# A change to a kernel

A Trainium2 kernel in raw Bass for eight cores. Each change is traced through the code before it is run; then its result is given, and at the end why.

## The inputs

From the reference program:

~~~python
kernel_name = 'mk_seq_preln_d1_jaxref_1024_ed0070'
def setup_inputs(seed: int = 0):
    np.random.seed(seed)
    _w = jnp.asarray
    def _L0_attn_setup():
        import jax, jax.numpy as jnp
        import numpy as np
        NUM_HEADS = 16
        USE_MASKING = True
        NEG_INF = -1000000000.0
        key = jax.random.key(seed)
        k1, k2 = jax.random.split(key)
        B, S, D = (2, 2048, 1024)
        x = jax.random.normal(k1, (B, S, D), dtype=jnp.float32)
        qkv_weights = jax.random.normal(k2, (D, 3 * D), dtype=jnp.float32) * (1.0 / np.sqrt(D))
        return {'x': x, 'qkv_weights': qkv_weights}
    _L0_attn_in = _L0_attn_setup()
    def _L0_ffn_setup():
        import jax, jax.numpy as jnp
        import numpy as np
        B, S, H = (2, 1024, 1024)
        DFF = 2048
        E = 8
        TOPK = 2
        def _expert_ffn(x, w1, b1, w2, b2, wg, bg, w3, b3):
            x1 = jnp.einsum('bsh,hf->bsf', x, w1) + b1
            x2 = jnp.einsum('bsh,hf->bsf', x, w2) + b2
            z = x1 * x2
            s = jax.nn.silu(jnp.einsum('bsf,fg->bsg', z, wg) + bg)
            return jnp.einsum('bsg,gh->bsh', s, w3) + b3
        key = jax.random.key(seed)
        ks = jax.random.split(key, 12)
        sc = 0.02
        return {'x': jax.random.normal(ks[0], (B, S, H), jnp.float32), 'gate_w': jax.random.normal(ks[1], (H, E), jnp.float32) * sc, 'gate_b': jnp.zeros((E,), jnp.float32), 'w1': jax.random.normal(ks[2], (E, H, DFF), jnp.float32) * sc, 'b1': jnp.zeros((E, DFF), jnp.float32), 'w2': jax.random.normal(ks[3], (E, H, DFF), jnp.float32) * sc, 'b2': jnp.zeros((E, DFF), jnp.float32), 'wg': jax.random.normal(ks[4], (E, DFF, DFF), jnp.float32) * sc, 'bg': jnp.zeros((E, DFF), jnp.float32), 'w3': jax.random.normal(ks[5], (E, DFF, H), jnp.float32) * sc, 'b3': jnp.zeros((E, H), jnp.float32)}
    _L0_ffn_in = _L0_ffn_setup()
    _d = {
        "L0_attn_x": _L0_attn_in["x"],
        "L0_attn_qkv_weights": _L0_attn_in["qkv_weights"],
        "L0_ffn_gate_w": _L0_ffn_in["gate_w"],
        "L0_ffn_gate_b": _L0_ffn_in["gate_b"],
        "L0_ffn_w1": _L0_ffn_in["w1"],
        "L0_ffn_b1": _L0_ffn_in["b1"],
        "L0_ffn_w2": _L0_ffn_in["w2"],
        "L0_ffn_b2": _L0_ffn_in["b2"],
        "L0_ffn_wg": _L0_ffn_in["wg"],
        "L0_ffn_bg": _L0_ffn_in["bg"],
        "L0_ffn_w3": _L0_ffn_in["w3"],
        "L0_ffn_b3": _L0_ffn_in["b3"],
    }
    _x0 = _d["L0_attn_x"]
    _d["L0_attn_x"] = jax.random.normal(jax.random.fold_in(jax.random.key(seed), 1), (4, 4096, 1024), dtype=_x0.dtype)
    del _x0
    return _d
~~~

## The kernel

This version passes the check below. Parts that the changes do not touch are left out, as marked.

~~~python
import numpy as np
import ml_dtypes
import collections
from contextlib import ExitStack
import concourse.bass as bass
import concourse.mybir as mybir
from concourse.bass_utils import run_bass_kernel_spmd
F32 = mybir.dt.float32
BF16 = mybir.dt.bfloat16
I32 = mybir.dt.int32
AF = mybir.ActivationFunctionType
ALU = mybir.AluOpType
AX = mybir.AxisListType
B, S, D = 4, 4096, 1024
NH, DH = 16, 64
E, DFF = 8, 2048
NT = 16
NT_SEQ = 32
HC = 8
FC = DFF // 128
GC = DFF // 128
NEG = -1.0e9
NHP = NH // 2
NPB = 6
PLAG = 3
def attention_order():
    ev = []
    def put(time, kind, hp, a, h=0, b=0):
        ev.append((time, len(ev), kind, hp, a, h, b))
    for p2 in range(NHP // 2):
        for m in range(16):
            put(2 * p2 - 1.4 + 1.3 * m / 16, "K", 2 * p2, m)
            put(2 * p2 - 0.45 + 1.35 * m / 16 if p2 else m / 32, "V", 2 * p2, m)
    for hp in range(NHP):
        for c in range(4):
            for h in range(2):
                put(hp - 0.42 + 0.05 * (2 * c + h) if hp else -0.05, "Q", hp, c, h)
        area = 0
        for i in range(NT):
# ... lines 40 to 63 left out
    order, ring, count = [], [None] * 3, collections.Counter()
    n = 0
    for _, _, kind, hp, a, h, b in ev:
# ... lines 67 to 75 left out
ORDER = attention_order()
TAKEN = {"K": "a_k", "Q": "a_q", "V": "v_v", "M": "v_m", "T": "v_t", "S": "a_p", "X": "v_x"}
TB = 256
NTT = TB // 128
CAP = 2048 // TB
NBLK = 4096 // TB + E - 1
NCH = 20
CHUNK = 4096
CST = {}
_o = 0
for _n, _w in (("iota8", 8), ("kT", CAP), ("tri", 64), ("ib", NBLK), ("icp", NCH), ("pcol", 1)):
    CST[_n] = (_o, _o + _w)
    _o += _w
NCST = _o
SEMS = (
    "g_qkv", "g_gate", "g_ones", "g_vones", "q_const", "v_self",
    "v_var", "a_sd", "v_nb", "a_xn", "p_tr", "v_xT", "v_add", "a_sq",
    "p_k", "a_k0", "a_k", "p_q", "a_q", "p_v", "v_v", "p_m", "v_m", "v_nm", "p_t", "v_t",
    "p_s", "a_p", "p_pv", "a_oc", "p_x", "v_x",
    "q_x2d", "q_zero", "v_lg", "v_top", "a_sig", "v_oh", "p_rank", "v_idx",
    "g_xd", "q_xr", "p_xt", "v_xT2", "p_g", "g_cast",
    "p_a2", "p_a", "a_x2", "v_z", "p_b", "a_s", "p_c", "v_y", "v_out", "q_out",
)
def build_program():
    nc = bass.Bass("TRN2", target_bir_lowering=False)
    din = {}
    din["x_seq"] = nc.dram_tensor("x_seq", [NT_SEQ, 128, D], F32, kind="ExternalInput").ap()
    din["wq"] = nc.dram_tensor("wq", [NHP * 128, 2 * D], F32, kind="ExternalInput").ap()
    din["wk"] = nc.dram_tensor("wk", [NHP // 2 * 128, 2 * D], F32, kind="ExternalInput").ap()
    din["wv"] = nc.dram_tensor("wv", [NHP // 2 * 128, 2 * D], F32, kind="ExternalInput").ap()
    din["gate_w"] = nc.dram_tensor("gate_w", [D, E], F32, kind="ExternalInput").ap()
    din["gate_b"] = nc.dram_tensor("gate_b", [1, E], F32, kind="ExternalInput").ap()
    din["wtab"] = nc.dram_tensor("wtab", [E * NCH * 128, CHUNK], F32, kind="ExternalInput").ap()
    din["btab"] = nc.dram_tensor("btab", [E * 128, 48], F32, kind="ExternalInput").ap()
    din["b3"] = nc.dram_tensor("b3", [E, D], F32, kind="ExternalInput").ap()
    din["cst"] = nc.dram_tensor("cst", [128, NCST], F32, kind="ExternalInput").ap()
    din["cbf"] = nc.dram_tensor("cbf", [128, 7 * 128], BF16, kind="ExternalInput").ap()
    din["ident_f"] = nc.dram_tensor("ident_f", [128, 128], F32, kind="ExternalInput").ap()
    out_hbm = nc.dram_tensor("out", [NT, 128, D], F32, kind="ExternalOutput").ap()
    scr = {}
    scr["wq"] = nc.dram_tensor("scr_wq", [NHP * 128, 2 * D], BF16, kind="Internal").ap()
    scr["wk"] = nc.dram_tensor("scr_wk", [NHP // 2 * 128, 2 * D], BF16, kind="Internal").ap()
    scr["wv"] = nc.dram_tensor("scr_wv", [NHP // 2 * 128, 2 * D], BF16, kind="Internal").ap()
    scr["att"] = nc.dram_tensor("scr_att", [NT, 128, D], F32, kind="Internal").ap()
    scr["w"] = nc.dram_tensor("scr_w", [E * NCH * 128, CHUNK], BF16, kind="Internal").ap()
    scr["b3"] = nc.dram_tensor("scr_b3", [E, D], BF16, kind="Internal").ap()
    scr["x2"] = nc.dram_tensor("scr_x2", [NT, 128, D], F32, kind="Internal").ap()
    scr["xd"] = nc.dram_tensor("scr_xd", [NBLK * TB, D], BF16, kind="Internal").ap()
    scr["y"] = nc.dram_tensor("scr_y", [NBLK * TB, D], F32, kind="Internal").ap()
    with ExitStack() as ctx:
        sb = lambda n, s_, dt: ctx.enter_context(nc.sbuf_tensor(n, s_, dt))
        sm = {n: ctx.enter_context(nc.semaphore(n)) for n in SEMS}
        xst_sem = [ctx.enter_context(nc.semaphore(f"q_xst{j}")) for j in range(8)]
        wq_sem, wk_sem, wv_sem = (ctx.enter_context(nc.semaphore(f"q_w{j}")) for j in "qkv")
        att_sem = [ctx.enter_context(nc.semaphore(f"q_att{j}")) for j in range(2)]
        xo_sem = [ctx.enter_context(nc.semaphore(f"q_xo{j}")) for j in range(NT)]
        w_sem = [ctx.enter_context(nc.semaphore(f"g_w{c}")) for c in range(NCH)]
        b_sem = [ctx.enter_context(nc.semaphore(f"g_b{j}")) for j in range(2)]
        b3_sem = [ctx.enter_context(nc.semaphore(f"g_b3{j}")) for j in range(2)]
        y_sem = [ctx.enter_context(nc.semaphore(f"q_y{j}")) for j in range(2 * NTT)]
        x2l_sem = [ctx.enter_context(nc.semaphore(f"q_x2l{j}")) for j in range(4)]
        ga_sem = [ctx.enter_context(nc.semaphore(f"g_ga{j}")) for j in range(4)]
        gb_sem = [ctx.enter_context(nc.semaphore(f"g_gb{j}")) for j in range(4)]
        st_sem = [ctx.enter_context(nc.semaphore(f"q_st{j}")) for j in range(4)]
        cbf = sb("cbf_sb", [128, 7 * 128], BF16)
        tri_sb, ident_bf, sel = (cbf[:, k * 128:(k + 1) * 128] for k in range(3))
        mask_max = [cbf[:, 384 + k * 128:512 + k * 128] for k in range(2)]
# ... lines 143 to 152 left out
        idx3 = sb("idx3", [128, NBLK], I32)
        actx = ctx.enter_context(ExitStack())
        asb = lambda n, s_, dt: actx.enter_context(nc.sbuf_tensor(n, s_, dt))
        aps = lambda n, s_, dt: actx.enter_context(nc.psum_tensor(n, s_, dt))
        xn1T = asb("xn1T", [128, HC * S], BF16)
        xn1T_v = xn1T[:, :].rearrange("p (c t) -> p c t", c=HC)
        vS = [asb(f"vS{j}", [128, NT_SEQ * 192], BF16) for j in range(3)]
        wq_sl = asb("wq_sl", [128, 2 * D], BF16)
        wk_sl = asb("wk_sl", [128, 2 * D], BF16)
        wv_sl = asb("wv_sl", [128, 2 * D], BF16)
        zero_sb = asb("zero_sb", [128, D], BF16)
        with ExitStack() as lctx:
            lsb = lambda n, s_, dt: lctx.enter_context(nc.sbuf_tensor(n, s_, dt))
            xst = [lsb(f"xst{j}", [128, D], F32) for j in range(8)]
            xnb = [lsb(f"xnb{j}", [128, D], BF16) for j in range(6)]
            bns = lsb("bns", [128, 48], F32)
            mv = [lsb(f"mv{j}", [128, 8], F32) for j in range(2)]
            sd1 = [lsb(f"sd1{j}", [128, 12], F32) for j in range(2)]
            psTR = [lctx.enter_context(nc.psum_tensor(f"psTR{j}", [128, 1024], BF16)) for j in range(4)]
        ident_f = asb("identf_sb", [128, 128], F32)
        kT = [asb(f"kT{j}", [128, S], BF16) for j in range(4)]
        qT = [asb(f"qT{j}", [128, 2 * NT * 128], BF16) for j in range(2)]
        nM = [asb(f"nM{j}", [128, 1024], BF16) for j in range(4)]
        pT = [asb(f"pT{j}", [128, 1024], BF16) for j in range(NPB)]
        ot = [asb(f"ot{j}", [128, 512], F32) for j in range(3)]
        att = [asb(f"att{j}", [128, 512], F32) for j in range(2)]
        nmc = [asb(f"nmc{j}", [128, 1024], BF16) for j in range(2)]
        pm = [asb(f"pm{j}", [128, 32], F32) for j in range(2)]
        nmx = asb("nmx", [128, 8], F32)
        rl = asb("rl", [128, 8], F32)
        ring = [aps(f"ring{j}", [128, 1024], F32) for j in range(3)]
        acc = aps("acc", [128, 1024], F32)
        actx.close()
        with ExitStack() as l2ctx:
            l2sb = lambda n, s_, dt: l2ctx.enter_context(nc.sbuf_tensor(n, s_, dt))
            l2ps = lambda n, s_, dt: l2ctx.enter_context(nc.psum_tensor(n, s_, dt))
            junk2 = l2sb("junk2", [128, D], BF16)
            xn2 = l2sb("xn2", [128, NT * D], BF16)
# ... lines 191 to 212 left out
        fsb = lambda n, s_, dt: ctx.enter_context(nc.sbuf_tensor(n, s_, dt))
        xrow = fsb("xrow", [128, NTT * D], BF16)
        xT = [fsb(f"xT{j}", [128, HC * TB], BF16) for j in range(2)]
        z_sb = fsb("z_sb", [128, FC * TB], BF16)
        s_sb = fsb("s_sb", [128, GC * TB], BF16)
        x2t = [fsb(f"x2t{j}", [128, TB], BF16) for j in range(2)]
        y_sb = fsb("y_sb", [128, NTT * D], F32)
        bias = [fsb(f"bias{j}", [128, 48], F32) for j in range(2)]
        b3r = [fsb(f"b3r{j}", [2, D], BF16) for j in range(2)]
        with ExitStack() as wctx:
            wbuf = [wctx.enter_context(nc.sbuf_tensor(f"wbuf{c}", [128, CHUNK], BF16)) for c in range(NCH)]
        psA1 = [ctx.enter_context(nc.psum_tensor(f"psA1{j}", [128, 512], F32)) for j in range(2)]
        psA2 = [ctx.enter_context(nc.psum_tensor(f"psA2{j}", [128, 512], F32)) for j in range(2)]
        psB = [ctx.enter_context(nc.psum_tensor(f"psB{j}", [128, 512], F32)) for j in range(2)]
        psC = [ctx.enter_context(nc.psum_tensor(f"psC{j}", [128, 512], F32)) for j in range(2)]
# ... lines 228 to 230 left out
        def cc(name):
            return cst[:, CST[name][0]:CST[name][1]]
        def te(buf):
            return buf[:, :].rearrange("p (t e) -> p t e", e=E)
        def per_tile(ap):
            return ap.rearrange("p (t o) -> p t o", o=1).broadcast_to([128, NT, E])
        def per_expert(ap, n):
            return ap.rearrange("p (o e) -> p o e", o=1).broadcast_to([128, n, E])
        def sync_program(q):
            q.dma_start(out=cbf[:, :], in_=din["cbf"]).then_inc(sm["q_const"], 16)
            q.dma_start(out=cst[:, :], in_=din["cst"]).then_inc(sm["q_const"], 16)
            for n in range(NT_SEQ):
                if n >= 8:
                    q.wait_ge(sm["a_xn"], n - 7)
                q.dma_start(out=xst[n % 8][:, :], in_=din["x_seq"][n]).then_inc(xst_sem[n % 8], 16)
            def load_q(hp):
                q.dma_start(out=wq_sl[:, :], in_=scr["wq"][hp * 128:(hp + 1) * 128, :]).then_inc(wq_sem, 16)
            def load_k(p2):
                q.dma_start(out=wk_sl[:, :], in_=scr["wk"][p2 * 128:(p2 + 1) * 128, :]).then_inc(wk_sem, 16)
            def load_v(p2):
                q.dma_start(out=wv_sl[:, :], in_=scr["wv"][p2 * 128:(p2 + 1) * 128, :]).then_inc(wv_sem, 16)
            def store_att(hp):
                for g in range(4):
                    n = hp * 4 + g
                    q.wait_ge(sm["v_x"], 2 * n + 2)
                    q.dma_start(out=scr["att"][4 * g:4 * g + 4, :, hp * 128:(hp + 1) * 128].rearrange("a p d -> p a d"),
                                in_=att[n % 2][:, :].rearrange("p (a d) -> p a d", a=4)).then_inc(att_sem[n % 2], 16)
            q.wait_ge(sm["g_qkv"], 48)
            load_k(0)
            load_q(0)
            load_v(0)
            q.wait_ge(sm["v_xT"], NT_SEQ)
            q.dma_start(out=ident_f[:, :], in_=din["ident_f"]).then_inc(sm["q_const"], 16)
            q.wait_ge(sm["g_ones"], 2)
            q.dma_start(out=scr["xd"].rearrange("(n p) d -> p n d", p=128),
                        in_=zero_sb[:, :].rearrange("p (o d) -> p o d", o=1).broadcast_to(
                            [128, NBLK * NTT, D])).then_inc(sm["q_zero"], 16)
            for hp in range(NHP):
                if hp % 2 == 0 and hp + 2 < NHP:
                    q.wait_ge(sm["p_k"], 16 * (hp // 2 + 1))
                    load_k(hp // 2 + 1)
                if hp + 1 < NHP:
                    q.wait_ge(sm["p_q"], 8 * (hp + 1))
                    load_q(hp + 1)
                if hp:
                    store_att(hp - 1)
                if hp % 2 and hp + 1 < NHP:
                    q.wait_ge(sm["p_v"], 16 * (hp // 2 + 1))
                    load_v(hp // 2 + 1)
            store_att(NHP - 1)
            for j in range(2):
                q.wait_ge(att_sem[j], 16 * NHP * 2)
            for i in range(NT):
                q.dma_start(out=x2[:, i * D:(i + 1) * D], in_=din["x_seq"][2 * i]).then_inc(xo_sem[i], 16)
                q.dma_start(out=atl[i][:, :], in_=scr["att"][i]).then_inc(xo_sem[i], 16)
            for i in range(NT):
                q.wait_ge(sm["v_add"], i + 1)
                q.dma_start(out=scr["x2"][i], in_=x2[:, i * D:(i + 1) * D]).then_inc(sm["q_x2d"], 16)
            q.wait_ge(sm["g_xd"], 32 * 16)
            q.wait_ge(sm["q_x2d"], 16 * NT)
            def load_rows(b):
                q.dma_start(out=xrow[:, :].rearrange("p (t d) -> p t d", t=NTT),
                            in_=scr["xd"][b * TB:(b + 1) * TB, :].rearrange("(t p) d -> p t d", p=128)
                            ).then_inc(sm["q_xr"], 16)
            load_rows(0)
            for b in range(NBLK):
                if b + 1 < NBLK:
                    q.wait_ge(sm["p_xt"], NTT * (b + 1))
                    load_rows(b + 1)
                for m in range(2 * NTT):
                    hh, tt = m // NTT, m % NTT
                    q.wait_ge(sm["v_y"], b * 2 * NTT + m + 1)
                    r = b * TB + tt * 128
                    q.dma_start(out=scr["y"][r:r + 128, hh * 512:(hh + 1) * 512],
                                in_=y_sb[:, tt * D + hh * 512:tt * D + (hh + 1) * 512]).then_inc(y_sem[m], 16)
            q.wait_ge(sm["p_c"], NBLK * 2 * NTT)
            for i in range(NT + 2):
                if i < NT:
                    j = i % 4
                    if i >= 4:
                        q.wait_ge(st_sem[j], 16 * (i // 4))
                    q.dma_start(out=xo[j][:, :], in_=scr["x2"][i]).then_inc(x2l_sem[j], 16)
                if i >= 2:
                    n = i - 2
                    q.wait_ge(sm["v_out"], n + 1)
                    q.dma_start(out=out_hbm[n], in_=xo[n % 4][:, :]).then_inc(st_sem[n % 4], 16)
            for j in range(4):
                q.wait_ge(st_sem[j], 16 * (NT // 4))
        def gpsimd_program(g):
            g.dma_start(out=scr["wk"], in_=din["wk"]).then_inc(sm["g_qkv"], 16)
            g.dma_start(out=scr["wq"], in_=din["wq"]).then_inc(sm["g_qkv"], 16)
            g.dma_start(out=scr["wv"], in_=din["wv"]).then_inc(sm["g_qkv"], 16)
            g.dma_start(out=gb_sb[:, :], in_=din["gate_b"]).then_inc(sm["g_gate"], 16)
            g.dma_start(out=gw_sb[:, :].rearrange("p (c e) -> p c e", c=HC),
                        in_=din["gate_w"].rearrange("(c p) e -> p c e", p=128)).then_inc(sm["g_gate"], 16)
            g.memset(ones_sb[:, :], 1.0).then_inc(sm["g_ones"], 1)
            g.memset(zero_sb[:, :], 0.0).then_inc(sm["g_ones"], 1)
            for j in range(3):
                g.memset(vS[j][:, :].rearrange("p (t f) -> p t f", f=192)[:, :, 64:128], 1.0).then_inc(sm["g_vones"], 1)
            g.wait_ge(sm["g_gate"], 32)
            g.wait_ge(sm["a_xn"], NT_SEQ)
            g.dma_start(out=scr["b3"], in_=din["b3"]).then_inc(sm["g_cast"], 16)
            rows = 4 * 128
            for n in range(E * NCH // 4):
                g.wait_ge(sm["g_cast"], 16 * (n + 1))
                g.dma_start(out=scr["w"][n * rows:(n + 1) * rows, :],
                            in_=din["wtab"][n * rows:(n + 1) * rows, :]).then_inc(sm["g_cast"], 16)
            g.wait_ge(sm["g_cast"], 16 * (E * NCH // 4 + 1))
            g.wait_ge(sm["q_zero"], 16)
            g.wait_ge(sm["a_xn"], NT_SEQ + NT)
            g.wait_ge(sm["v_idx"], 1)
            for i in range(NT):
                for dst in (dst1, dst2):
                    g.indirect_dma_start(out=scr["xd"], out_offset=bass.IndirectOffsetOnAxis(ap=dst[:, i:i + 1], axis=0),
                                         in_=xn2[:, i * D:(i + 1) * D], in_offset=None).then_inc(sm["g_xd"], 16)
            last_row = g.to_reg(E * NCH * 128 - 1)
            g.wait_ge(sm["g_xd"], 32 * 16)
            g.wait_ge(sm["q_x2d"], 16 * NT)
            for b in range(NBLK):
                j = b % 2
                if b >= 2:
                    g.wait_ge(sm["a_s"], GC * (b - 1))
                    g.wait_ge(sm["v_z"], FC * (b - 1))
                    g.wait_ge(sm["p_c"], 2 * NTT * (b - 1))
                g.indirect_dma_start(out=bias[j][:, :], out_offset=None, in_=din["btab"],
                                     in_offset=bass.IndirectOffsetOnAxis(ap=idxb[:, b:b + 1], axis=0)
                                     ).then_inc(b_sem[j], 16)
                g.indirect_dma_start(out=b3r[j][:, :], out_offset=None, in_=scr["b3"],
                                     in_offset=bass.IndirectOffsetOnAxis(ap=idx3[0:2, b:b + 1], axis=0)
                                     ).then_inc(b3_sem[j], 16)
                for c in range(NCH):
# ... lines 362 to 365 left out
                    elif b:
                        g.wait_ge(sm["p_c"], 2 * NTT * (b - 1) + NTT * ((c - 16) // 2 + 1))
                    g.indirect_dma_start(out=wbuf[c][:, :], out_offset=None, in_=scr["w"],
                                         in_offset=bass.IndirectOffsetOnAxis(
                                             ap=idxw[:, b * NCH + c:b * NCH + c + 1], axis=0),
                                         bounds_check=last_row, oob_is_err=False
                                         ).then_inc(w_sem[c], 16)
            g.wait_ge(sm["p_c"], NBLK * 2 * NTT)
            for m in range(2 * NTT):
                g.wait_ge(y_sem[m], 16 * NBLK)
            for i in range(NT):
                j = i % 4
                if i >= 4:
                    g.wait_ge(sm["v_out"], i - 3)
                g.indirect_dma_start(out=ya[j][:, :], out_offset=None, in_=scr["y"],
                                     in_offset=bass.IndirectOffsetOnAxis(ap=dst1[:, i:i + 1], axis=0)
                                     ).then_inc(ga_sem[j], 16)
                g.indirect_dma_start(out=yb[j][:, :], out_offset=None, in_=scr["y"],
                                     in_offset=bass.IndirectOffsetOnAxis(ap=dst2[:, i:i + 1], axis=0)
                                     ).then_inc(gb_sem[j], 16)
        def tensor_program(t):
            t.wait_ge(sm["q_const"], 32)
            for n in range(NT_SEQ):
                t.wait_ge(sm["a_xn"], n + 1)
                if n >= 4:
                    t.wait_ge(sm["v_xT"], n - 3)
# ... lines 392 to 394 left out
                ins.then_inc(sm["p_tr"], 1)
            t.wait_ge(sm["v_xT"], NT_SEQ)
            t.wait_ge(sm["g_vones"], 3)
            t.wait_ge(sm["q_const"], 48)
            count = collections.Counter()
            for kind, hp, a, h, b, slot, before in ORDER:
                if before:
                    t.wait_ge(sm[TAKEN[before[0]]], before[1])
                ps = ring[slot] if slot is not None else acc
                kb, qb, vb = kT[hp % 4], qT[hp % 2], vS[hp % 3]
                n4 = hp * 4 + a
                if kind == "K":
                    t.wait_ge(wk_sem, 16 * (hp // 2 + 1))
                    for k in range(2):
                        tok = (2 * a + k) * 128
                        for hc in range(HC):
                            ins = t.matmul(ps[:, k * 256:(k + 1) * 256], xn1T_v[:, hc, tok:tok + 128],
                                           wk_sl[:, hc * 256:(hc + 1) * 256], start=(hc == 0 and k == 0),
                                           stop=(hc == HC - 1 and k == 1))
                    ins.then_inc(sm["p_k"], 1)
                elif kind == "Q":
                    t.wait_ge(wq_sem, 16 * (hp + 1))
                    for hc in range(HC):
                        own = xn1T_v[:, hc, a * 1024:(a + 1) * 1024].rearrange("p (j o t) -> p j o t", o=2, t=128)
                        ins = t.matmul(ps[:, 0:512].rearrange("p (j t) -> p j t", t=128),
                                       wq_sl[:, hc * 256 + h * 128:hc * 256 + h * 128 + 128],
                                       own[:, :, 0, :], start=(hc == 0), stop=(hc == HC - 1))
                    ins.then_inc(sm["p_q"], 1)
                elif kind == "V":
                    t.wait_ge(wv_sem, 16 * (hp // 2 + 1))
                    for k in range(2):
                        for hc in range(HC):
                            tok = xn1T_v[:, hc, a * 256:(a + 1) * 256].rearrange("p (x r) -> p x r", r=2)
                            ins = t.matmul(ps[:, k * 256:(k + 1) * 256], tok[:, :, k],
                                           wv_sl[:, hc * 256:(hc + 1) * 256], start=(hc == 0 and k == 0),
                                           stop=(hc == HC - 1 and k == 1))
                    ins.then_inc(sm["p_v"], 1)
                elif kind == "M":
                    diag = b == a // 4
                    w = 128 * min(4, a + 1 - 4 * b)
                    t.wait_ge(sm["a_k"], 16 * (hp // 2 + 1))
                    t.wait_ge(sm["a_q"], hp * 8 + a // 4 * 2 + h + 1)
# ... lines 437 to 453 left out
                elif kind == "S":
                    c0 = 128 * max(0, b - 4 * a)
                    diag = b >= 4 * a
                    t.wait_ge(sm["a_k"], 16 * (hp // 2 + 1))
# ... lines 458 to 474 left out
                elif kind == "P":
                    n = count["P"]
                    count["P"] += 1
                    n8 = n4 * 2 + h
                    c0 = 128 * max(0, b - 4 * a)
                    t.wait_ge(sm["a_p"], n + 1)
                    t.wait_ge(sm["v_v"], hp // 2 * 16 + b + 1)
# ... lines 482 to 489 left out
                else:
# ... lines 491 to 495 left out
                    ins.then_inc(sm["p_x"], 1)
            t.wait_ge(sm["g_gate"], 32)
            t.wait_ge(sm["g_ones"], 1)
            for i in range(NT):
                sl, n = i % 2, NT_SEQ + i
                t.wait_ge(sm["a_xn"], n + 1)
                if i >= 2:
                    t.wait_ge(sm["v_xT"], n - 1)
# ... lines 504 to 524 left out
            def rows_back(b, tt):
                if tt == 0:
                    t.wait_ge(sm["q_xr"], 16 * (b + 1))
                if b >= 2:
                    t.wait_ge(sm["v_y"], (b - 1) * 2 * NTT)
                for hc in range(HC):
                    ins = t.transpose(psC[tt % 2][:, :].bitcast(BF16)[:, hc * 128:(hc + 1) * 128],
                                      xrow[:, tt * D + hc * 128: tt * D + (hc + 1) * 128], ident_bf)
                ins.then_inc(sm["p_xt"], 1)
# ... lines 534 to 536 left out
            for b in range(NBLK):
                x = xT[b % 2]
                t.wait_ge(sm["v_xT2"], NTT * (b + 1))
                for f in range(FC):
                    j, m = f % 2, b * FC + f
# ... lines 542 to 546 left out
                    for ps, wb in ((psA2, wbuf[f // 4 * 2 + 1]), (psA1, wbuf[f // 4 * 2])):
                        for hc in range(HC):
                            o = hc * 512 + (f % 4) * 128
                            ins = t.matmul(ps[j][:, 0:TB], wb[:, o:o + 128], x[:, hc * TB:(hc + 1) * TB],
                                           start=(hc == 0), stop=(hc == HC - 1))
                        ins.then_inc(sm["p_a2" if ps is psA2 else "p_a"], 1)
                for gc in range(GC):
                    j, m = gc % 2, b * GC + gc
# ... lines 555 to 567 left out
                if b + 1 < NBLK:
                    t.wait_ge(sm["v_xT2"], NTT * (b + 2))
                t.wait_ge(b3_sem[b % 2], 16 * (b // 2 + 1))
                for m in range(2 * NTT):
# ... lines 572 to 586 left out
        def vector_program(v):
            own = [0]
            def step(ins):
                ins.then_inc(sm["v_self"], 1)
                own[0] += 1
            def settle():
                v.wait_ge(sm["v_self"], own[0])
            def stats(n4):
                for k in range(4):
# ... lines 596 to 606 left out
            def scales(n4):
                v.wait_ge(sm["a_sd"], n4 + 1)
                step(v.reciprocal(sd1[n4 % 2][:, 4:8], sd1[n4 % 2][:, 0:4]))
                settle()
                v.scalar_tensor_tensor(sd1[n4 % 2][:, 8:12],
                                       mv[n4 % 2][:, :].rearrange("p (k o) -> p k o", o=2)[:, :, 0], -1.0,
                                       sd1[n4 % 2][:, 4:8], ALU.mult, ALU.mult).then_inc(sm["v_nb"], 1)
            stats(0)
            for n4 in range(NT_SEQ // 4):
                scales(n4)
                if n4 + 1 < NT_SEQ // 4:
                    stats(n4 + 1)
                for n in range(n4 * 4, n4 * 4 + 4):
                    v.wait_ge(sm["p_tr"], n + 1)
                    v.tensor_copy(xn1T_v[:, :, n * 128:(n + 1) * 128],
                                  psTR[n % 4][:, :].rearrange("p (c q2) -> p c q2", c=HC)).then_inc(sm["v_xT"], 1)
            v.wait_ge(sm["v_xT"], NT_SEQ)
            v.wait_ge(sm["g_vones"], 3)
            for j in range(2):
                step(v.memset(nmc[j][:, :], 0.0))
            done = collections.Counter()
            for kind, hp, a, h, b, slot, before in ORDER:
                done[kind] += 1
                ps = ring[slot] if slot is not None else acc
                n4 = hp * 4 + a
                if kind == "V":
# ... lines 633 to 641 left out
                elif kind == "M":
# ... lines 643 to 646 left out
                    v.tensor_reduce(p4[:, a % 4, h, b:b + 1],
                                    ps[:, :].rearrange("p (r f) -> p r f", r=2)[:, :, 0:w],
                                    AX.XY, ALU.max).then_inc(sm["v_m"], 1)
                    if a % 4 == 3 and h == 1 and b == a // 4:
                        g = a // 4
                        nx = nmx[:, :].rearrange("p (t h) -> p t h", h=2)
                        nc5 = nmc[n4 % 2][:, :].rearrange("p (h t r c) -> p t h r c", t=4, h=2, r=2)
                        v.wait_ge(sm["v_m"], done["M"])
                        step(v.tensor_reduce(nx, p4[:, :, :, 0:g + 1], AX.X, ALU.max, negate=True))
                        settle()
                        if n4 >= 2:
# ... lines 658 to 662 left out
                            ins = v.tensor_tensor(nc5[:, :, :, r, 1], nx, nc5[:, :, :, r, 0], ALU.subtract)
                            if r == 0:
                                step(ins)
                        ins.then_inc(sm["v_nm"], 1)
                elif kind == "T":
                    v.wait_ge(sm["p_t"], done["T"])
                    v.tensor_copy(nM[n4 % 4][:, :], ps[:, 0:512].bitcast(BF16)).then_inc(sm["v_t"], 1)
                elif kind == "X":
                    n8 = n4 * 2 + h
                    p3 = ps[:, 0:512].rearrange("p (t f) -> p t f", f=128)
                    r4 = rl[:, h * 4:h * 4 + 4]
                    v.wait_ge(sm["p_x"], n8 + 1)
                    if n4 >= 2:
                        v.wait_ge(att_sem[n4 % 2], 16 * (n4 // 2))
                    step(v.reciprocal(r4, p3[:, :, 64 if h == 0 else 0]))
                    settle()
                    v.tensor_tensor(att[n4 % 2][:, :].rearrange("p (t h f) -> p t h f", h=2, f=64)[:, :, h, :],
                                    p3[:, :, h * 64:h * 64 + 64],
                                    r4.rearrange("p (t o) -> p t o", o=1).broadcast_to([128, 4, 64]),
                                    ALU.mult).then_inc(sm["v_x"], 1)
            def residual(i4):
                for i in range(4 * i4, 4 * i4 + 4):
                    v.wait_ge(xo_sem[i], 32)
                    v.scalar_tensor_tensor(x2[:, i * D:(i + 1) * D], x2[:, i * D:(i + 1) * D], 1.0, atl[i][:, :],
                                           ALU.mult, ALU.add, accum_out=sm1[:, i:i + 1]).then_inc(sm["v_add"], 1)
            def col(k, i4):
                return st2[:, k * NT + 4 * i4:k * NT + 4 * i4 + 4]
            settle()
            v.wait_ge(sm["v_x"], 8 * NHP)
            residual(0)
            for i4 in range(NT // 4):
# ... lines 694 to 700 left out
                v.tensor_tensor(col(2, i4), col(1, i4), col(2, i4), ALU.subtract).then_inc(sm["v_var"], 1)
                v.wait_ge(sm["a_sd"], NT_SEQ // 4 + i4 + 1)
                step(v.reciprocal(col(3, i4), col(2, i4)))
                settle()
# ... lines 705 to 708 left out
                for i in range(4 * i4, 4 * i4 + 4):
                    v.wait_ge(sm["p_tr"], NT_SEQ + i + 1)
                    v.tensor_copy(xn2T[i % 2][:, :], psT2[i % 2][:, :]).then_inc(sm["v_xT"], 1)
                    v.wait_ge(sm["p_g"], i + 1)
# ... lines 713 to 774 left out
            step(v.tensor_tensor(idxw[:, :].rearrange("p (b c) -> p b c", c=NCH),
                                 eb[:, NBLK:2 * NBLK].rearrange("p (b o) -> p b o", o=1).broadcast_to(
                                     [128, NBLK, NCH]),
                                 cc("icp").rearrange("p (o c) -> p o c", o=1).broadcast_to([128, NBLK, NCH]),
                                 ALU.add))
            settle()
# ... lines 781 to 783 left out
            def rows_kept(b, tt):
                v.wait_ge(sm["p_xt"], b * NTT + tt + 1)
                v.tensor_copy(xT[b % 2][:, :].rearrange("p (c q2) -> p c q2", c=HC)[:, :, tt * 128:(tt + 1) * 128],
                              psC[tt % 2][:, :].bitcast(BF16).rearrange("p (c q2) -> p c q2", c=HC)
                              ).then_inc(sm["v_xT2"], 1)
            for tt in range(NTT):
                rows_kept(0, tt)
            for b in range(NBLK):
# ... lines 792 to 799 left out
                if b + 1 < NBLK:
                    for tt in range(NTT):
                        rows_kept(b + 1, tt)
                for m in range(2 * NTT):
                    hh, tt = m // NTT, m % NTT
                    v.wait_ge(sm["p_c"], b * 2 * NTT + m + 1)
                    if b:
                        v.wait_ge(y_sem[m], 16 * b)
# ... lines 808 to 820 left out
        def scalar_program(a):
            def roots(n4, buf):
                a.wait_ge(sm["v_var"], n4 + 1)
                a.activation(buf, buf, AF.Sqrt).then_inc(sm["a_sd"], 1)
            roots(0, sd1[0][:, 0:4])
            for n4 in range(NT_SEQ // 4):
                a.wait_ge(sm["v_nb"], n4 + 1)
                for k in range(4):
                    n = n4 * 4 + k
                    if n >= 6:
                        a.wait_ge(sm["p_tr"], n - 5)
                    a.activation(xnb[n % 6][:, :], xst[n % 8][:, :], AF.Identity, bias=sd1[n4 % 2][:, 8 + k:9 + k],
                                 scale=sd1[n4 % 2][:, 4 + k:5 + k]).then_inc(sm["a_xn"], 1)
                if n4 + 1 < NT_SEQ // 4:
                    roots(n4 + 1, sd1[(n4 + 1) % 2][:, 0:4])
            a.wait_ge(sm["v_xT"], NT_SEQ)
            done = collections.Counter()
            for kind, hp, g, h, b, slot, before in ORDER:
                done[kind] += 1
                ps = ring[slot] if slot is not None else acc
                if kind == "K":
                    a.wait_ge(sm["p_k"], done["K"])
                    for k in range(2):
                        ins = a.activation(kT[(hp + k) % 4][:, :].rearrange("p (x t) -> p x t", t=32)[
                                               :, :, 2 * g:2 * g + 2],
                                           ps[:, 0:512].rearrange("p (t w x) -> p w x t", t=2, w=2)[:, k],
                                           AF.Copy)
                        if k == 0:
                            ins.then_inc(sm["a_k0"], 1)
# ... lines 850 to 854 left out
                elif kind == "S":
                    n = done["S"]
                    c0 = 128 * max(0, b - 4 * g)
                    a.wait_ge(sm["p_s"], n)
                    if n > NPB:
# ... lines 860 to 869 left out
            def squares(i4):
                for i in range(4 * i4, 4 * i4 + 4):
                    a.wait_ge(sm["v_add"], i + 1)
                    if i:
                        a.wait_ge(sm["a_sq"], i)
                    a.activation(junk2[:, :], x2[:, i * D:(i + 1) * D], AF.Square,
                                 accum_out=sq1[:, i:i + 1]).then_inc(sm["a_sq"], 1)
            squares(0)
            for i4 in range(NT // 4):
                roots(NT_SEQ // 4 + i4, st2[:, 2 * NT + 4 * i4:2 * NT + 4 * i4 + 4])
                a.wait_ge(sm["v_nb"], NT_SEQ // 4 + i4 + 1)
                for i in range(4 * i4, 4 * i4 + 4):
                    a.activation(xn2[:, i * D:(i + 1) * D], x2[:, i * D:(i + 1) * D], AF.Identity,
                                 bias=st2[:, 4 * NT + i:4 * NT + i + 1],
                                 scale=st2[:, 3 * NT + i:3 * NT + i + 1]).then_inc(sm["a_xn"], 1)
                if i4 + 1 < NT // 4:
                    squares(i4 + 1)
# ... lines 887 to 889 left out
            for b in range(NBLK):
# ... lines 891 to 899 left out
                for gc in range(GC):
                    m = b * GC + gc
                    a.wait_ge(sm["p_b"], m + 1)
                    if gc == 0 and b:
                        a.wait_ge(sm["p_c"], 2 * NTT * b)
                    a.activation(s_sb[:, gc * TB:(gc + 1) * TB], psB[gc % 2][:, 0:TB], AF.Silu,
                                 bias=bs[:, 32 + gc:33 + gc]).then_inc(sm["a_s"], 1)
# ... lines 907 to 913 left out
_CACHE = {}
def _get_program():
    if "nc" not in _CACHE:
        _CACHE["nc"] = build_program()
    return _CACHE["nc"]
# ... lines 919 to 925 left out
    wv = np.ascontiguousarray(wv3.reshape(HC, 128, NHP // 2, 256).transpose(2, 1, 0, 3))
# ... lines 927 to 932 left out
    for n, nm in ((0, "w1"), (1, "w2")):
# ... lines 934 to 937 left out
    for n, nm in ((0, "b1"), (1, "b2"), (2, "bg")):
        btab[:, :, n * 16:(n + 1) * 16] = arr(nm).reshape(E, 16, 128).transpose(0, 2, 1)
    cst = np.empty((128, NCST), np.float32)
    for nm, val in (("iota8", np.arange(E)), ("kT", TB * np.arange(CAP)), ("tri", np.tril(np.ones((E, E))).reshape(-1)),
                    ("ib", np.arange(NBLK)), ("icp", None), ("pcol", np.arange(128)[:, None])):
# ... lines 943 to 965 left out
        wq = wq3.reshape(HC, 128, NHP, 2, 64)[..., b_of[p]].transpose(2, 1, 0, 3, 4)
        wqs.append(np.ascontiguousarray(np.stack([wq, wq], axis=4)).reshape(NHP * 128, 2 * D))
        wk = wk3.reshape(HC, 128, NHP // 2, 4, 64)[..., d_of[p]].transpose(2, 1, 0, 3, 4)
# ... lines 969 to 986 left out
~~~

## The check

Each version is built for the chip and then run in the instruction-level simulator with its race detector on. The run must end, and the outputs must be finite and agree with the reference within bounds. A version can fail by a data race, a semaphore race, a deadlock, NaN or inf, wrong values, a read of memory that it has not written, or a refusal by the build. The simulator fills memory that was never written with NaN and refuses most reads of bytes that still belong to an earlier tile. The race detector takes semaphore waits and drains, with what follows from them, as order. Queue order serves between TensorE's matmuls and transposes, except in the row-tile case below; on another engine it does not order a compute instruction's write after an earlier compute instruction's read, whatever the distance. It also counts as data races, when nothing orders them, two engines on one PSUM bank and 32-partition quadrant, reads included; two matmuls from different row tiles of one tiling mode into one bank and quadrant; and two Pool instructions in which different Q7 cores both read or both write the same 16 partitions, the cores being counted from each operand's start partition. A wait on an engine's compute instruction covers its earlier compute instructions. Most reads of SBUF or PSUM bytes last written under another tensor's name are refused, padding included.

## Change 1, to the kernel above

~~~diff
--- before.py
+++ after.py
@@ -88,7 +88,7 @@
     _o += _w
 NCST = _o
 SEMS = (
-    "g_qkv", "g_gate", "g_ones", "g_vones", "q_const", "v_self",
+    "g_wk0", "g_wq0", "g_wv0", "g_qkv", "g_gate", "g_ones", "g_vones", "q_const", "v_self",
     "v_var", "a_sd", "v_nb", "a_xn", "p_tr", "v_xT", "v_add", "a_sq",
     "p_k", "a_k0", "a_k", "p_q", "a_q", "p_v", "v_v", "p_m", "v_m", "v_nm", "p_t", "v_t",
     "p_s", "a_p", "p_pv", "a_oc", "p_x", "v_x",
@@ -127,7 +127,7 @@
         sm = {n: ctx.enter_context(nc.semaphore(n)) for n in SEMS}
         xst_sem = [ctx.enter_context(nc.semaphore(f"q_xst{j}")) for j in range(8)]
         wq_sem, wk_sem, wv_sem = (ctx.enter_context(nc.semaphore(f"q_w{j}")) for j in "qkv")
-        att_sem = [ctx.enter_context(nc.semaphore(f"q_att{j}")) for j in range(2)]
+        att_sem = [ctx.enter_context(nc.semaphore(f"q_att{j}")) for j in range(4)]
         xo_sem = [ctx.enter_context(nc.semaphore(f"q_xo{j}")) for j in range(NT)]
         w_sem = [ctx.enter_context(nc.semaphore(f"g_w{c}")) for c in range(NCH)]
         b_sem = [ctx.enter_context(nc.semaphore(f"g_b{j}")) for j in range(2)]
@@ -175,7 +175,7 @@
         nM = [asb(f"nM{j}", [128, 1024], BF16) for j in range(4)]
         pT = [asb(f"pT{j}", [128, 1024], BF16) for j in range(NPB)]
         ot = [asb(f"ot{j}", [128, 512], F32) for j in range(3)]
-        att = [asb(f"att{j}", [128, 512], F32) for j in range(2)]
+        att = [asb(f"att{j}", [128, 512], F32) for j in range(4)]
         nmc = [asb(f"nmc{j}", [128, 1024], BF16) for j in range(2)]
         pm = [asb(f"pm{j}", [128, 32], F32) for j in range(2)]
         nmx = asb("nmx", [128, 8], F32)
@@ -254,17 +254,10 @@
                     n = hp * 4 + g
                     q.wait_ge(sm["v_x"], 2 * n + 2)
                     q.dma_start(out=scr["att"][4 * g:4 * g + 4, :, hp * 128:(hp + 1) * 128].rearrange("a p d -> p a d"),
-                                in_=att[n % 2][:, :].rearrange("p (a d) -> p a d", a=4)).then_inc(att_sem[n % 2], 16)
-            q.wait_ge(sm["g_qkv"], 48)
-            load_k(0)
-            load_q(0)
-            load_v(0)
+                                in_=att[n % 4][:, :].rearrange("p (a d) -> p a d", a=4)).then_inc(att_sem[n % 4], 16)
             q.wait_ge(sm["v_xT"], NT_SEQ)
             q.dma_start(out=ident_f[:, :], in_=din["ident_f"]).then_inc(sm["q_const"], 16)
-            q.wait_ge(sm["g_ones"], 2)
-            q.dma_start(out=scr["xd"].rearrange("(n p) d -> p n d", p=128),
-                        in_=zero_sb[:, :].rearrange("p (o d) -> p o d", o=1).broadcast_to(
-                            [128, NBLK * NTT, D])).then_inc(sm["q_zero"], 16)
+            q.wait_ge(sm["g_qkv"], 48)
             for hp in range(NHP):
                 if hp % 2 == 0 and hp + 2 < NHP:
                     q.wait_ge(sm["p_k"], 16 * (hp // 2 + 1))
@@ -272,14 +265,14 @@
                 if hp + 1 < NHP:
                     q.wait_ge(sm["p_q"], 8 * (hp + 1))
                     load_q(hp + 1)
-                if hp:
-                    store_att(hp - 1)
                 if hp % 2 and hp + 1 < NHP:
                     q.wait_ge(sm["p_v"], 16 * (hp // 2 + 1))
                     load_v(hp // 2 + 1)
+                if hp:
+                    store_att(hp - 1)
             store_att(NHP - 1)
-            for j in range(2):
-                q.wait_ge(att_sem[j], 16 * NHP * 2)
+            for j in range(4):
+                q.wait_ge(att_sem[j], 16 * NHP)
             for i in range(NT):
                 q.dma_start(out=x2[:, i * D:(i + 1) * D], in_=din["x_seq"][2 * i]).then_inc(xo_sem[i], 16)
                 q.dma_start(out=atl[i][:, :], in_=scr["att"][i]).then_inc(xo_sem[i], 16)
@@ -317,9 +310,8 @@
             for j in range(4):
                 q.wait_ge(st_sem[j], 16 * (NT // 4))
         def gpsimd_program(g):
-            g.dma_start(out=scr["wk"], in_=din["wk"]).then_inc(sm["g_qkv"], 16)
-            g.dma_start(out=scr["wq"], in_=din["wq"]).then_inc(sm["g_qkv"], 16)
-            g.dma_start(out=scr["wv"], in_=din["wv"]).then_inc(sm["g_qkv"], 16)
+            for buf, nm, sem in ((wk_sl, "wk", sm["g_wk0"]), (wq_sl, "wq", sm["g_wq0"]), (wv_sl, "wv", sm["g_wv0"])):
+                g.dma_start(out=buf[:, :], in_=din[nm][0:128, :]).then_inc(sem, 16)
             g.dma_start(out=gb_sb[:, :], in_=din["gate_b"]).then_inc(sm["g_gate"], 16)
             g.dma_start(out=gw_sb[:, :].rearrange("p (c e) -> p c e", c=HC),
                         in_=din["gate_w"].rearrange("(c p) e -> p c e", p=128)).then_inc(sm["g_gate"], 16)
@@ -328,7 +320,10 @@
             for j in range(3):
                 g.memset(vS[j][:, :].rearrange("p (t f) -> p t f", f=192)[:, :, 64:128], 1.0).then_inc(sm["g_vones"], 1)
             g.wait_ge(sm["g_gate"], 32)
-            g.wait_ge(sm["a_xn"], NT_SEQ)
+            g.wait_ge(sm["a_xn"], NT_SEQ - 8)
+            for nm in ("wq", "wk", "wv"):
+                g.dma_start(out=scr[nm][128:, :], in_=din[nm][128:, :]).then_inc(sm["g_qkv"], 16)
+            g.wait_ge(sm["g_qkv"], 48)
             g.dma_start(out=scr["b3"], in_=din["b3"]).then_inc(sm["g_cast"], 16)
             rows = 4 * 128
             for n in range(E * NCH // 4):
@@ -404,7 +399,7 @@
                 kb, qb, vb = kT[hp % 4], qT[hp % 2], vS[hp % 3]
                 n4 = hp * 4 + a
                 if kind == "K":
-                    t.wait_ge(wk_sem, 16 * (hp // 2 + 1))
+                    t.wait_ge(wk_sem if hp else sm["g_wk0"], 16 * max(1, hp // 2))
                     for k in range(2):
                         tok = (2 * a + k) * 128
                         for hc in range(HC):
@@ -413,7 +408,7 @@
                                            stop=(hc == HC - 1 and k == 1))
                     ins.then_inc(sm["p_k"], 1)
                 elif kind == "Q":
-                    t.wait_ge(wq_sem, 16 * (hp + 1))
+                    t.wait_ge(wq_sem if hp else sm["g_wq0"], 16 * max(1, hp))
                     for hc in range(HC):
                         own = xn1T_v[:, hc, a * 1024:(a + 1) * 1024].rearrange("p (j o t) -> p j o t", o=2, t=128)
                         ins = t.matmul(ps[:, 0:512].rearrange("p (j t) -> p j t", t=128),
@@ -421,7 +416,7 @@
                                        own[:, :, 0, :], start=(hc == 0), stop=(hc == HC - 1))
                     ins.then_inc(sm["p_q"], 1)
                 elif kind == "V":
-                    t.wait_ge(wv_sem, 16 * (hp // 2 + 1))
+                    t.wait_ge(wv_sem if hp else sm["g_wv0"], 16 * max(1, hp // 2))
                     for k in range(2):
                         for hc in range(HC):
                             tok = xn1T_v[:, hc, a * 256:(a + 1) * 256].rearrange("p (x r) -> p x r", r=2)
@@ -672,11 +667,11 @@
                     p3 = ps[:, 0:512].rearrange("p (t f) -> p t f", f=128)
                     r4 = rl[:, h * 4:h * 4 + 4]
                     v.wait_ge(sm["p_x"], n8 + 1)
-                    if n4 >= 2:
-                        v.wait_ge(att_sem[n4 % 2], 16 * (n4 // 2))
+                    if n4 >= 4:
+                        v.wait_ge(att_sem[n4 % 4], 16 * (n4 // 4))
                     step(v.reciprocal(r4, p3[:, :, 64 if h == 0 else 0]))
                     settle()
-                    v.tensor_tensor(att[n4 % 2][:, :].rearrange("p (t h f) -> p t h f", h=2, f=64)[:, :, h, :],
+                    v.tensor_tensor(att[n4 % 4][:, :].rearrange("p (t h f) -> p t h f", h=2, f=64)[:, :, h, :],
                                     p3[:, :, h * 64:h * 64 + 64],
                                     r4.rearrange("p (t o) -> p t o", o=1).broadcast_to([128, 4, 64]),
                                     ALU.mult).then_inc(sm["v_x"], 1)
@@ -834,6 +829,10 @@
                 if n4 + 1 < NT_SEQ // 4:
                     roots(n4 + 1, sd1[(n4 + 1) % 2][:, 0:4])
             a.wait_ge(sm["v_xT"], NT_SEQ)
+            a.wait_ge(sm["g_ones"], 2)
+            a.dma_start(out=scr["xd"].rearrange("(n p) d -> p n d", p=128),
+                        in_=zero_sb[:, :].rearrange("p (o d) -> p o d", o=1).broadcast_to(
+                            [128, NBLK * NTT, D])).then_inc(sm["q_zero"], 16)
             done = collections.Counter()
             for kind, hp, g, h, b, slot, before in ORDER:
                 done[kind] += 1
~~~

### Trace

1. The diff, hunk by hunk.
 - SEMS gains `g_wk0`, `g_wq0` and `g_wv0`.
 - `att_sem` and `att` go from 2 to 4 entries.
 - `sync_program`: `store_att` uses `n % 4`; the first three weight loads and the `q_zero` DMA leave; the `g_qkv` wait moves below the `ident_f` load; `load_v` precedes `store_att`; the closing waits become `16 * NHP` on four semaphores.
 - `gpsimd_program`: rows 0:128 of the weights go straight into `wk_sl`, `wq_sl`, `wv_sl`; the remaining rows go to `scr` after `a_xn` reaches 24, followed by a `g_qkv` wait.
 - `tensor_program`: new waits for K, Q and V.
 - `vector_program`: X indexes `att` and `att_sem` by `n4 % 4`.
 - `scalar_program`: the zero fill of `scr["xd"]` from `zero_sb` is now issued there, with `q_zero`.

2. Space. `att` grows by 4096 bytes per partition. From `xn1T` up, the attention phase holds 65536 + 36864 + 12288 + 2048 = 116736. Then come `ident_f` 512, `kT` 32768, `qT` 16384, `nM` 8192, `pT` 12288, `ot` 6144, `att` 8192, `nmc` 4096, `pm` 256 and `nmx` with `rl` 64, for 205632 in all. The expert phase starts at the same base: `xrow` 4096, `xT` 8192, `z_sb` 8192, `s_sb` 8192, `x2t` 1024, `y_sb` 8192, `bias` 384, `b3r` 4096, `wbuf` 163840, for 206208. That unchanged phase is 576 bytes larger and builds, so the attention phase fits.

3. New operands. The direct loads read F32 `din[nm][0:128, :]`, shape [128, 2048], and write BF16 tiles of the same shape. The Trainium skill's DMA page ties a cast during DMA to the GpSimd queue, which issues these. The three tiles lie below the `lctx` tensors, so no staging tile aliases them. Legal.

4. Does each matmul wait for its own weights?
 - K: `hp` = 0 waits `g_wk0` 16; `hp` = 2, 4, 6 wait `wk_sem` 16, 32, 48, and `load_k(1)`, `(2)`, `(3)` give exactly these.
 - Q: `hp` = 1 waits 16, `hp` = 7 waits 112, matching `load_q(1)` to `load_q(7)`.
 - V: `hp` = 2, 4, 6 wait 16, 32, 48.
 - Overwrite: `load_k(1)` follows `q.wait_ge(sm["p_k"], 16)`, which follows TensorE's wait on `g_wk0`, so both the direct load and its readers are finished. `p_q` and `p_v` do the same for the others.
 Each reload waits until the previous count was consumed, so no two increments compete.

5. Are the `scr` rows written before they are read? Rows from 128 on are covered by three increments of 16 on `g_qkv`, and SP waits 48 before the loop. Rows 0:128 are unwritten, but the smallest loads are `load_k(1)`, `load_q(1)`, `load_v(1)`. The pool's `a_xn` target of 24 depends only on the `xst` loads and the statistics, which need nothing from the moved DMAs. No cycle there.

6. Four `att` slots. `n4` = 0 to 3 need no wait. `n4` = 4 waits `att_sem[0]` 16, the store of `n` = 0; `n4` = 8 waits 32; `n4` = 31 waits `att_sem[3]` 16·7 = 112. Each semaphore gets 8 stores, total 128 = `16 * NHP`. Counts agree.

7. Can the reordered SP loop block X? At `hp` = 1, SP needs `p_q` 16 and `p_v` 16 before `store_att(0)`. In the printed times, V of the first pair ends before 0.5 and Q of `hp` = 1 near 0.93; X of `hp` = 1 is the first to need those stores. At `hp` = 3, `p_v` 32 comes from V events ending near 2.82, before X of `hp` = 3. The rest of `attention_order` is left out (lines 40 to 63 and 67 to 75); the printed times show no cycle.

8. The zero fill's start. `a.wait_ge(sm["g_ones"], 2)` orders the pool's memset of `zero_sb` before the read. On the DRAM side, `g.wait_ge(sm["q_zero"], 16)` stands before the scatter into `scr["xd"]`. Both of those are ordered.

9. The zero fill's end on the SBUF side: who overwrites `zero_sb`, and is the DMA's read finished by then? `zero_sb` is an `asb` tensor at offsets 114688 to 116736 from the attention base. `actx.close()` frees it, and the second-layer tensors start at that base: `junk2` 2048, then `xn2` 32768, ending at 34816. The other declarations are left out, but `x2` with 16 F32 tiles takes 65536 and the sixteen `atl` tiles, sized by their full-row loads, take another 65536. If these two follow in either order, the first ends at 100352 and the second covers `zero_sb`: `atl[3]`, or the tile `i` = 3 of `x2`.

10. What precedes those writes? The SP loop `for i in range(NT)` loads `x2` and `atl[i]` after waiting `att_sem[j]` at 128. No statement in `sync_program` waits on `q_zero`, and that program is printed in full. The printed wait on `q_zero` is the pool's, and its later increments, `g_xd`, are awaited by SP only after the `x2` and `atl` loads have been issued.

11. Before the change, the fill sat on SP ahead of every `store_att`. The DMA page says that, within one queue of an engine, when a later descriptor completes, an earlier one has finished reading. Both the fill and the stores have 128 partitions as their slowest dimension, hence all 16 engines, so the final `att_sem` waits covered the read. Now the fill is on the ACT queue and the stores on SP; for these two, on different queues, the same page leaves only the completion semaphore.

12. Could ACT's later work close it? SP's `v_x` waits reach back through P and `a_p` to ACT instructions after `a.dma_start`. That shows the fill was issued, not that its transfer ended; completion is reported by `q_zero` alone. In `scalar_program`, the left-out lines sit in the K, S and later branches, so a `q_zero` wait there cannot be excluded, but none is printed. The read of `zero_sb` by the fill and the SP write over the same bytes thus appear unordered.

13. Weighing. Weight counts, `att` slots, space and the `scr["xd"]` order close. What remains is a write-after-read across two DMA queues on the bytes of `zero_sb`. The fill probably ends long before in time, so values would be right and nothing would hang; the fault would show as a race report. The uncertainty is the hidden layout and how the detector credits the issuing engine. The forecast is a data race at the first layer-two load that lands on `zero_sb`.

Verdict before the run: it fails with a data race (chance of passing: 32 in 100).

### Result

The version failed with a data race.

~~~text
RaceCondition: Single-core race (core 0)
WRITE(atl2) without proper synchronization with prior op READ(zero_sb) that updates q_zero to 16, but this WRITE only waited on q_zero >= 0. Both are SDMA packets (numbered per (queue, engine) ring, over the whole run, in the order their producers registered them): prior is packets on HWDGE queue of Activation (qActDynamicHW) engines 0,1,2,3,4,5,6,7,8,9,10,11,12,13,14,15 (#0 on engine 0); current is packets on HWDGE queue of SP (qSPDynamicHW) engines 0,1,2,3,4,5,6,7,8,9,10,11,12,13,14,15 (#85 on engine 0): different DMA queues, and nothing but a waited semaphore orders packets across queues. R [cut]
Prior Instruction I-37750 : ACT DMACopy out=[dt.bfloat16@scr_xd_set:[[1024, 128], [131072, 46], [1, 1024]]] in=[dt.bfloat16@zero_sb_set:[[1024, 128], [0, 46], [1, 1024]]] queue=qActDynamicHW mode=Copy oob_is_err=True cce_op=AluOpType.bypass single_packet=False ant_dge_precooked=True  update:S[q_zero]+=16
Current Instruction I-206 :  SP DMACopy out=[dt.float32@atl2_set:[[1024, 128], [1, 1024]]] in=[dt.float32@scr_att_set+262144:[[1024, 128], [1, 1024]]] queue=qSPDynamicHW mode=Copy oob_is_err=True cce_op=AluOpType.bypass single_packet=False ant_dge_precooked=True  update:S[q_xo2]+=16
~~~

## Trying a fix

Steps 9 to 12 found it: the ACT fill reads `zero_sb` and raises `q_zero` to 16, while SP's load I-206 writes `atl2`, not the guessed `atl[3]`, having waited for `q_zero` >= 0. SP needs the count before its layer-two loads.

~~~diff
--- before.py
+++ after.py
@@ -274,4 +274,5 @@
             for j in range(4):
                 q.wait_ge(att_sem[j], 16 * NHP)
+            q.wait_ge(sm["q_zero"], 16)
             for i in range(NT):
                 q.dma_start(out=x2[:, i * D:(i + 1) * D], in_=din["x_seq"][2 * i]).then_inc(xo_sem[i], 16)
~~~

The wait stands before every `x2` and `atl` load, so each tile that may cover `zero_sb` is ordered after the fill's read. Later expert loads on the Pool queue already follow its own wait for 16. The fill is the only increment of `q_zero` and needs only `v_xT` 32 and `g_ones` 2, both reached before attention, so no cycle appears. No space is added. The remaining risk is a fault hidden by the first or in left-out lines. Chance of passing: 90 in 100.

The patched version passed the check.

The pass confirms that SP lacked a wait on `q_zero` before its layer-two loads; the patched version was not run on a chip. It cures the fault and keeps the whole change; loads off the bytes of `zero_sb` now wait too. No other printed place needs the wait. The forecast's "needs only `v_xT` 32 and `g_ones` 2" is incomplete: ACT first passes waits on `v_var`, `v_nb` and `p_tr`, all met before attention.

## Why change 1 failed

Between the packets of these two DMAs, on the ACT and SP queues, a completion semaphore that SP waits on, itself or through a chain of waits that leads to it, is the only order; the message asks for a waited semaphore across queues and the Trainium skill's DMA page agrees. SP's `v_x` waits show at most that ACT had issued the fill.

Before the change the fill and the stores shared SP's queue, and each was spread over all 16 engines. Within one such ring a later packet's write comes after an earlier packet's read, so the `att_sem` waits covered it.

On a chip the order is likewise not guaranteed. The fill has all of attention to finish 46 × 128 rows, and rows spoiled by a late read would likely be padding that no gather uses. Actual damage is therefore unclear, not run.

The trace in hindsight. Steps 9 to 12 reached the real cause, with step 10 deciding.

Step 5 is false where it says the `a_xn` target "depends only on the `xst` loads and the statistics". From `n` = 6 ACT also waits `p_tr`, so it depends on TensorE's transposes, which wait `q_const` 32 and, from `n` = 4, `v_xT`. None of these needs the moved DMAs, so its finding of no cycle stands.

Step 9's "`atl[3]`, or the tile `i` = 3 of `x2`" follows correctly from its "If these two follow in either order", but that guess at left-out declarations did not hold.

Step 12 left a hidden ACT wait open; the message shows that no `q_zero` wait covered the write. Step 7 rested on a partly left-out order; the patched version keeps that loop, which settles it for the simulator.

To carry over. When a DMA moves to another engine's queue, find who later reuses its source bytes, including tensors allocated after a scope closes, and check that a wait on that DMA's own semaphore comes before the reuse, on the issuing engine itself or through a chain of waits that leads to it. Completion of DMAs on the old queue no longer covers its read.
